# A change to a kernel

A Trainium2 kernel in raw Bass. Each change is traced through the code before it is run; then its result is given, and at the end why.

## The inputs

The reference program's inputs, by name, type and shape:

~~~text
x: float32 [4, 128, 128, 128]
L0_conv_ln0_g: float32 [128]
L0_conv_ln0_b: float32 [128]
L0_conv_ln1_g: float32 [128]
L0_conv_ln1_b: float32 [128]
L0_conv_ln2_g: float32 [128]
L0_conv_ln2_b: float32 [128]
L0_conv_W_out: float32 [128, 128]
L0_conv_W_whiten: float32 [128, 128]
L0_conv_W_key: float32 [512, 128]
L0_conv_W_recep: float32 [128, 128]
L0_conv_W_value: float32 [128, 512]
L0_ffn_gate_w: float32 [64, 128]
L0_ffn_gate_b: float32 [64]
L0_ffn_weight1: float32 [64, 129, 512]
L0_ffn_weight2: float32 [64, 513, 128]
~~~

## The kernel

This version passes the check below. Parts that the changes do not touch are left out, as marked.

~~~python
from contextlib import ExitStack
import concourse.bass as bass
from concourse import mybir
F32 = mybir.dt.float32
F32R = mybir.dt.float32r
U32 = mybir.dt.uint32
ALU = mybir.AluOpType
ACT = mybir.ActivationFunctionType
AX = mybir.AxisListType
P = 128
BATCH, TOKENS = 4, 128 * 128
HALF = 512
UNIT = 2 * HALF
GROUPS = UNIT // P
PAIR_UNITS = TOKENS // HALF
UNITS = BATCH // 2 * PAIR_UNITS
HID = 512
CHUNKS = HID // P
EXPERTS, TOPK, FFN = 64, 8, 512
FC = FFN // P
# ... lines 21 to 27 stand in the diff
for _name, _n in (("g0", P), ("b0", P), ("w_out", P), ("w_whiten", P), ("w_key", HID), ("w_recep", P),
                  ("w_value", HID), ("gate_w", EXPERTS), ("g1", 1), ("b1", 1), ("g2", 1), ("b2", 1),
                  ("gate_b", 1), ("ffn_b1", EXPERTS * FC), ("ffn_b2", EXPERTS)):
    COL[_name] = (_at, _at + _n)
    _at += _n
COLS = _at
# ... lines 34 to 40 stand in the diff
        def sb(name, shape, dt=F32):
            return ctx.enter_context(nc.sbuf_tensor(name, shape, dt))
        def sem(name):
            return ctx.enter_context(nc.semaphore(name))
        C = sb("constants", [P, COLS])
# ... lines 46 to 49 left out
        w_lo = sb("w_key_recep_lo", [P, HID + P], F32R)
        w_gate = sb("w_gate_centred", [P, EXPERTS])
        centre = sb("centre", [P, P])
        bias_kr = sb("bias_key_recep", [P, CHUNKS + 1])
        g_half = sb("minus_half", [P, 2 * TOPK])
# ... lines 55 to 77 stand in the diff
        sm = [sb(f"sums{n}", [P, GROUPS, 2]) for n in range(4)]
        df = [sb(f"diffs{n}", [P, GROUPS]) for n in range(4)]
        va = [sb(f"var{n}", [P, GROUPS]) for n in range(4)]
        neg_mean = [sb(f"neg_mean{n}", [P, GROUPS]) for n in range(2)] + [None, None]
        shift1 = sb("shift1", [P, GROUPS])
        rstd = [sb(f"rstd{n}", [P, GROUPS]) for n in range(4)]
        mx = sb("unit_max8", [P, 2, TOPK])
        mi = sb("unit_index8", [P, 2, TOPK], U32)
        neg = sb("unit_neg_max", [P, 2])
# ... lines 87 to 93 stand in the diff
        v8 = sb("top_values", [P, 2, TOPK])
        pos = sb("top_pos", [P, 2, TOPK], U32)
        posf = sb("top_pos_f", [P, 2, TOPK])
        seq = sb("top_token", [P, 2 * TOPK])
        rows_t = sb("row_parts", [P, 4, 2 * TOPK], U32)
# ... lines 99 to 110 left out
        g_rstd = sb("g_rstd", [P, 2 * TOPK])
        pooled = sb("pooled", [P, 2, 2, P])
        pooled_t = sb("pooled_chan", [P, BATCH, EXPERTS])
        hpre = sb("expert_pre", [P, 2, FC * FG * BATCH])
        hact = sb("expert_hidden", [P, 2, FC * FG * BATCH])
# ... lines 116 to 136 stand in the diff
        fold_mm, fold_raw, fold_bias, fold_ready = sem("fold_mm"), sem("fold_raw"), sem("fold_bias"), sem("fold_ready")
        iota_ready = sem("iota_ready")
        stats_ready = [sem(f"stats_ready{n}") for n in range(4)]
        ln_steps = [sem(f"ln_steps{n}") for n in range(4)]
        z_ready = [sem(f"z_ready{n}") for n in range(4)]
        t0_steps = sem("t0_steps")
        z1_turned, y1_ready, tanh_ready, silu_ready = sem("z1_turned"), sem("y1_ready"), sem("tanh_ready"), sem("silu_ready")
        att_done, t1_ready, res_ready = sem("att_done"), sem("t1_ready"), sem("res_ready")
        z2_turned, y2_ready, y2_lo_ready = sem("z2_turned"), sem("y2_ready"), sem("y2_lo_ready")
        fold_centre, fold_mm2, fold_lo = sem("fold_centre"), sem("fold_mm2"), sem("fold_lo")
        up_copied, up_turned, down_copied = sem("up_copied"), sem("up_turned"), sem("down_copied")
        recep_done, recep_ready = sem("recep_done"), sem("recep_ready")
        key_done, relu_done, value_done = sem("key_done"), sem("relu_done"), sem("value_done")
        sq_done = sem("sq_done")
        rk_ready, rk_turned, x1_ready = sem("rk_ready"), sem("rk_turned"), sem("x1_ready")
        z3_turned, tn_ready = sem("z3_turned"), sem("tn_ready")
        gate_done, lg_ready = sem("gate_done"), sem("lg_ready")
        max_ready, index_ready, neg_ready, exp_ready, cand_kept = (
            sem("max_ready"), sem("index_ready"), sem("neg_ready"), sem("exp_ready"), sem("cand_kept"))
        pick, negm_ready, emax_ready, den_ready = sem("pick"), sem("negm_ready"), sem("emax_ready"), sem("den_ready")
        rows_ready, gathered, probs_ready = sem("rows_ready"), sem("gathered"), sem("probs_ready")
        g_stats_ready, g_ln, pooling, pool_turned = sem("g_stats_ready"), sem("g_ln"), sem("pooling"), sem("pool_turned")
        pooled_ready, up_done, pre_ready, gelu_ready, down_done = (
            sem("pooled_ready"), sem("up_done"), sem("pre_ready"), sem("gelu_ready"), sem("down_done"))
        rowb_ready, row_turned, row_copied = sem("rowb_ready"), sem("row_turned"), sem("row_copied")
        ffnt_ready, ffn_turned, ffno_ready, added_done, final_ready, scattered = (
            sem("ffnt_ready"), sem("ffn_turned"), sem("ffno_ready"), sem("added_done"), sem("final_ready"), sem("scattered"))
# ... lines 164 to 201 stand in the diff
                    wait(sp, x1_ready, b)
# ... lines 203 to 216 stand in the diff
            tt(out=sums, in0=stat[:, :, 1:3], in1=stat[:, :, 4:6], op=ALU.add).then_inc(s, 1)
            tt(out=diff, in0=stat[:, :, 1], in1=stat[:, :, 4], op=ALU.subtract).then_inc(s, 1)
            base(2)
            tt(out=diff, in0=diff, in1=diff, op=ALU.mult).then_inc(s, 1)
            ts(var, sums[:, :, 1], scale / P, eps, ALU.mult, ALU.add).then_inc(s, 1)
            if neg_mu is not None:
                ts(neg_mu, sums[:, :, 0], -0.5, None, ALU.mult).then_inc(s, 1)
                n = 6
            base(3)
            tt(out=diff, in0=diff, in1=quarter, op=ALU.mult).then_inc(s, 1)
            base(n)
            tt(out=var, in0=var, in1=diff, op=ALU.add).then_inc(s, 1)
            base(n + 1)
            tt(out=rs, in0=var, in1=exponent, op=ALU.pow).then_inc(s, 1)
            if shift is not None:
                base(n + 2)
                tt(out=shift, in0=neg_mu, in1=rs, op=ALU.mult).then_inc(s, 1)
        @block.gpsimd
        def _(pool):
            def ln(n, u):
                wait(pool, stats_ready[n], u)
                wait(pool, z_ready[n], at(u, -1))
                ln_on_pool(pool, ln_steps[n], lambda k: wait(pool, ln_steps[n], u, LN_STEPS[n], k),
                           st[n][:, :, :], sm[n][:, :, :], df[n][:, :], va[n][:, :],
# ... lines 241 to 270 stand in the diff
                nc.gpsimd.memset(g_quarter[:, n, :], LN[n][0] / 4).then_inc(pool_const, 1)
            pool.wait_ge(pool_const, 4)
            nc.gpsimd.affine_select(out=ident[:, :], in_=ident[:, :], compare_op=ALU.not_equal, fill=1.0, base=0,
                                    pattern=[[-1, P]], channel_multiplier=1).then_inc(pool_const, 1)
            nc.gpsimd.iota(iota_i[:, 0, :], pattern=[[1, CAND]], base=0, channel_multiplier=0).then_inc(pool_const, 1)
            nc.gpsimd.iota(iota_i[:, 1, :], pattern=[[HALF, PAIR_UNITS], [0, TOPK]], base=0,
# ... lines 277 to 281 left out
            run_steps(pool, step)
            for par in range(2):
                pool.wait_ge(x1_stored[par], 16 * (UNITS // 2))
            for q in range(2):
                pool.wait_ge(rows_ready, q + 1)
                for k in range(TOPK):
                    nc.gpsimd.indirect_dma_start(
                        out=picked[:, q * TOPK + k, :], out_offset=None, in_=out.rearrange("u p (g c) -> (u p g) c", c=P),
                        in_offset=bass.IndirectOffsetOnAxis(ap=rows[:, q * TOPK + k:q * TOPK + k + 1], axis=0)
# ... lines 291 to 294 left out
            for q in range(2):
                pool.wait_ge(final_ready, q + 1)
                for k in range(TOPK):
                    if q or k:
                        pool.wait_ge(scattered, 16 * (q * TOPK + k))
                    nc.gpsimd.indirect_dma_start(
                        out=out.rearrange("u p (g c) -> (u p g) c", c=P),
                        out_offset=bass.IndirectOffsetOnAxis(ap=rows[:, q * TOPK + k:q * TOPK + k + 1], axis=0),
# ... lines 303 to 305 left out
        def _(act):
            def relu(i, ch):
                wait(act, key_done, i, CHUNKS, ch + 1)
                wait(act, value_done, at(i, -1), CHUNKS, ch + 1)
                nc.scalar.activation(hid[:, ch, :], kps[ch % 2][:, :], ACT.Relu,
                                     bias=bias_kr[:, ch:ch + 1]).then_inc(relu_done, 1)
            def square(i, ch):
# ... lines 313 to 345 stand in the diff
                    for g in range(GROUPS):
# ... lines 347 to 369 stand in the diff
            nc.scalar.activation(hid[:, 0, HID:HID + P], kps[0][:, HID:HID + P], ACT.Copy).then_inc(fold_raw, 1)
            nc.scalar.activation(hid[:, 1, 0:HID + P], kps[0][:, 0:HID + P], ACT.Identity,
                                 scale=col("g2")).then_inc(fold_raw, 1)
            nc.scalar.activation(w_out[:, :], col("w_out"), ACT.Copy, scale=0.5).then_inc(fold_ready, 1)
            act.wait_ge(fold_bias, 1)
            nc.scalar.activation(bias_kr[:, 0:CHUNKS], ms[:, 0:CHUNKS], ACT.Copy).then_inc(fold_ready, 1)
            nc.scalar.activation(bias_kr[:, CHUNKS:CHUNKS + 1], ms[:, CHUNKS:CHUNKS + 1], ACT.Copy,
                                 scale=0.5).then_inc(fold_ready, 1)
            act.wait_ge(fold_mm2, 1)
            nc.scalar.activation(w_kr[:, :], kps[1][:, 0:HID + P], ACT.Copy).then_inc(fold_ready, 1)
            nc.scalar.activation(w_hi[:, :], kps[1][:, 0:HID + P], ACT.Copy).then_inc(fold_ready, 1)
            nc.scalar.activation(w_gate[:, :], kv[:, 0:EXPERTS], ACT.Copy).then_inc(fold_ready, 1)
            act.wait_ge(fold_ready, 6)
            run_steps(act, step)
            act.wait_ge(cand_kept, 2 * UNITS)
            act.wait_ge(negm_ready, 1)
            for q in range(2):
                nc.scalar.activation(
                    e_max[:, q, :], cval[:, q * CAND:(q + 1) * CAND].rearrange("p (u k) -> p u k", k=TOPK)[:, :, 0],
                    ACT.Exp, bias=neg_m[:, q:q + 1]).then_inc(emax_ready, 1)
                nc.scalar.activation(prob[:, q, :], v8[:, q, :], ACT.Exp, bias=neg_m[:, q:q + 1]).then_inc(emax_ready, 1)
            for q in range(2):
                act.wait_ge(row_turned, q + 1)
                nc.scalar.activation(row_all[:, q, :], kps[q][:, :], ACT.Copy).then_inc(row_copied, 1)
            def copy_up(g):
# ... lines 395 to 397 left out
                nc.scalar.activation(up_sb[:, g % 2, :], kv[:, HALF * (g % 2):HALF * (g % 2 + 1)],
                                     ACT.Copy).then_inc(up_copied, 1)
            copy_up(0)
            for g in range(LOTS):
                if g + 1 < LOTS:
                    copy_up(g + 1)
                act.wait_ge(pre_ready, g + 1)
                if g >= 2:
                    act.wait_ge(down_done, g - 1)
                nc.scalar.activation(hact[:, g % 2, :], hpre[:, g % 2, :], ACT.Gelu).then_inc(gelu_ready, 1)
        @block.vector
        def _(dve):
            ts, tt, stt = nc.vector.tensor_scalar, nc.vector.tensor_tensor, nc.vector.scalar_tensor_tensor
            def stats(n, src, u):
                for g in range(GROUPS):
                    last = nc.vector.bn_stats(st[n][:, g, :], src[:, g, :])
# ... lines 414 to 483 stand in the diff
            tt(w_lo[:, :], w_kr[:, :], w_hi[:, :].bitcast(F32), ALU.subtract).then_inc(fold_lo, 1)
            run_steps(dve, step)
            count = [0]
            def then(ins):
# ... lines 488 to 490 left out
            dve.wait_ge(cand_kept, 2 * UNITS)
            dve.wait_ge(exp_ready, UNITS)
            dve.wait_ge(iota_ready, 1)
            then(ts(half_bit[:, :], half_bit[:, :], 6, 2, ALU.logical_shift_right, ALU.logical_shift_left))
# ... lines 495 to 498 left out
            ts(neg_m[:, :], v8[:, :, 0], -1.0, None, ALU.mult).then_inc(negm_ready, 1)
            nc.vector.max_index(pos[:, 0, :], v8[:, 0, :], vals[0])
            tt(idxs, idxs, iota_f[:, 1:2, :].to_broadcast([P, 2, CAND]), ALU.add)
            then(nc.vector.max_index(pos[:, 1, :], v8[:, 1, :], vals[1]))
            then(nc.vector.tensor_copy(posf[:, :, :], pos[:, :, :]))
            for q in range(2):
                for k in range(TOPK):
                    last = stt(out=junk2[q][:, k * CAND:(k + 1) * CAND], in0=iota_f[:, 0, :], scalar=posf[:, q, k:k + 1], in1=idxs[:, q, :],
                               op0=ALU.is_equal, op1=ALU.mult, accum_out=seq[:, q * TOPK + k:q * TOPK + k + 1])
# ... lines 508 to 510 left out
            ts(r[:, 1, :], r[:, 0, :], 9, 10, ALU.logical_shift_right, ALU.logical_shift_left)
            ts(r[:, 2, :], r[:, 0, :], P - 1, 3, ALU.bitwise_and, ALU.logical_shift_left)
            then(ts(r[:, 3, :], r[:, 0, :], 7, 3, ALU.logical_shift_right, ALU.bitwise_and))
            tt(r[:, 1, :], r[:, 1, :], r[:, 2, :], ALU.bitwise_or)
            then(tt(r[:, 3, :], r[:, 3, :], half_bit[:, :], ALU.bitwise_or))
            then(tt(r[:, 1, :], r[:, 1, :], r[:, 3, :], ALU.bitwise_or))
            for q in range(2):
                w = slice(q * TOPK, (q + 1) * TOPK)
                ts(rows[:, w], r[:, 1, w], q * 2 * TOKENS, None, ALU.bitwise_or).then_inc(rows_ready, 1)
            dve.wait_ge(rows_ready, 2)
            then(nc.vector.tensor_copy(rowsf[:, :], rows[:, :]))
            for q in range(2):
                dve.wait_ge(emax_ready, 2 * q + 2)
                then(stt(out=junk[:, q * PAIR_UNITS:(q + 1) * PAIR_UNITS], in0=e_max[:, q, :], scalar=1.0,
                         in1=csum[:, q * PAIR_UNITS:(q + 1) * PAIR_UNITS], op0=ALU.mult, op1=ALU.mult,
                         accum_out=den[:, q:q + 1]))
# ... lines 527 to 551 left out
            nc.vector.tensor_copy(pooled_t[:, :, :].rearrange("p b e -> p (b e)"), ms[:, 0:2 * P]).then_inc(pooled_ready, 1)
            def add_share(q, k):
                if k == 0:
                    dve.wait_ge(row_copied, q + 1)
                dst = part if k else share[:, q, :]
# ... lines 557 to 560 left out
            b1 = col("ffn_b1").rearrange("p (g e f) -> p g f e", g=LOTS, e=FG)
            for g in range(LOTS):
# ... lines 563 to 566 left out
                tt(hpre[:, g % 2, :].rearrange("p (f e b) -> p f e b", f=FC, e=FG),
                   kps[0][:, HALF * (g % 2):HALF * (g % 2 + 1)].rearrange("p (f e r) -> p f e r", f=FC, e=FG)[:, :, :, 0:BATCH],
                   b1[:, g, :, :][:, :, :, None].to_broadcast([P, FC, FG, BATCH]), ALU.add).then_inc(pre_ready, 1)
            half = LOTS // 2
            for n, src in enumerate((kps[1], ms)):
                dve.wait_ge(down_done, half * (n + 1))
                nc.vector.tensor_copy(down_sb[:, n * half:(n + 1) * half, :].rearrange("p g c -> p (g c)"),
                                      src[:, :]).then_inc(down_copied, 1)
            dve.wait_ge(ffn_turned, 1)
            for n, src in enumerate((kv, kps[0])):
                for b in range(BATCH):
                    last = tt(ffn_t[:, b, n * half * FG:(n + 1) * half * FG].rearrange("p (g e) -> p g e", e=FG),
                              src[:, :].rearrange("p (g e r) -> p g e r", e=FG, r=32)[:, :, :, b],
                              col("ffn_b2")[:, n * half * FG:(n + 1) * half * FG].rearrange("p (g e) -> p g e", e=FG),
                              ALU.add)
            last.then_inc(ffnt_ready, 1)
            dve.wait_ge(ffn_turned, 2)
            nc.vector.tensor_copy(ffn_o[:, :, :].rearrange("p q c -> p (q c)"), ms[:, 0:2 * P]).then_inc(ffno_ready, 1)
            for q in range(2):
                dve.wait_ge(added_done, q + 1)
                tt(final[:, q * TOPK:(q + 1) * TOPK, :].rearrange("p k c -> p (k c)"),
                   picked[:, q * TOPK:(q + 1) * TOPK, :].rearrange("p k c -> p (k c)"), kps[q][:, :],
                   ALU.add).then_inc(final_ready, 1)
        @block.tensor
        def _(pe):
            mm, turn = nc.tensor.matmul, nc.tensor.transpose
            def turn_all(src, done):
                for g in range(GROUPS):
                    last = turn(ms[:, g * P:(g + 1) * P], src(g), ident[:, :])
                last.then_inc(done, 1)
            def project(dst, i, w, first):
                for n, (wt, y) in enumerate(((w_hi, y2_hi), (w_lo, y2_hi), (w_hi, y2_lo))):
                    if first and n == 2:
                        wait(pe, y2_lo_ready, i)
                    for h in range(2):
                        last = mm(dst[:, h * HALF:(h + 1) * HALF], wt[:, w:w + P],
                                  y[:, i[0] % 2, h * HALF:(h + 1) * HALF], start=(n == 0), stop=(n == 2))
                return last
# ... lines 605 to 679 stand in the diff
            pe.wait_ge(fold_raw, 3)
            for ch in range(CHUNKS + 1):
                last = mm(ms[:, ch:ch + 1], hid[:, 0, ch * P:(ch + 1) * P], col("b2"), start=True, stop=True)
            last.then_inc(fold_bias, 1)
            pe.wait_ge(fold_centre, 1)
            mm(kps[1][:, 0:HID], centre[:, :], hid[:, 1, 0:HID], start=True, stop=True)
            mm(kps[1][:, HID:HID + P], centre[:, :], hid[:, 1, HID:HID + P], start=True, stop=True)
            mm(kv[:, 0:EXPERTS], centre[:, :], col("gate_w"), start=True, stop=True).then_inc(fold_mm2, 1)
            pe.wait_ge(fold_ready, 6)
            pe.wait_ge(fold_lo, 1)
            run_steps(pe, step)
            pe.wait_ge(rowb_ready, 1)
            for q in range(2):
                for k in range(TOPK):
                    last = turn(kps[q][:, k * P:(k + 1) * P], row_b[:, q * TOPK + k, :], ident[:, :])
                last.then_inc(row_turned, 1)
            pe.wait_ge(pooling, 1)
            for q in range(2):
                last = turn(ms[:, q * P:(q + 1) * P], pooled[:, q, 0, :], ident[:, :])
            last.then_inc(pool_turned, 1)
            pe.wait_ge(pooled_ready, 1)
            def up(g):
                pe.wait_ge(lot_loaded[g % RING], 16 * (g // RING + 1))
                if g >= 2:
# ... lines 704 to 710 stand in the diff
                pe.wait_ge(up_copied, g + 1)
                if g >= 2:
                    pe.wait_ge(pre_ready, g - 1)
                else:
                    pe.wait_ge(row_copied, 2)
                for f in range(FC):
                    o = HALF * (g % 2) + f * P
                    last = turn(kps[0][:, o:o + P], up_sb[:, g % 2, f * P:(f + 1) * P], ident[:, :])
                last.then_inc(up_turned, 1)
            def down(g):
                pe.wait_ge(gelu_ready, g + 1)
                dst, o = (kps[1], ms)[g // (LOTS // 2)], g % (LOTS // 2) * P
                for e in range(FG):
                    for f in range(FC):
# ... lines 725 to 731 stand in the diff
                    up(g)
                if 1 <= g <= LOTS:
                    turn_up(g - 1)
                if g >= 2:
                    down(g - 2)
            pe.wait_ge(pre_ready, LOTS)
            for n, dst in enumerate((kv, kps[0])):
                pe.wait_ge(down_copied, n + 1)
                for g in range(LOTS // 2):
                    last = turn(dst[:, g * P:(g + 1) * P], down_sb[:, n * (LOTS // 2) + g, :], ident[:, :])
            last.then_inc(ffn_turned, 1)
            pe.wait_ge(ffnt_ready, 1)
            for q in range(2):
                last = turn(ms[:, q * P:(q + 1) * P],
# ... lines 746 to 748 left out
            for q in range(2):
                for k in range(TOPK):
                    last = mm(kps[q][:, k * P:(k + 1) * P], share[:, q, k * P:(k + 1) * P], ffn_o[:, q, :],
                              start=True, stop=True)
                last.then_inc(added_done, 1)
def kernel(**inputs):
# ... lines 755 to 758 left out
    t = a["x"].reshape(2, 2, P, PAIR_UNITS, HALF // P, P).transpose(0, 3, 5, 1, 4, 2)
    x = np.ascontiguousarray(t).reshape(UNITS, P, GROUPS * P)
    c = np.empty((P, COLS), np.float32)
    parts = {
        "g0": np.broadcast_to(a["L0_conv_ln0_g"], (P, P)), "b0": np.broadcast_to(a["L0_conv_ln0_b"], (P, P)),
        "w_out": a["L0_conv_W_out"].T, "w_whiten": a["L0_conv_W_whiten"], "w_key": a["L0_conv_W_key"].T,
        "w_recep": a["L0_conv_W_recep"].T,
        "w_value": a["L0_conv_W_value"].T.reshape(CHUNKS, P, P).transpose(1, 0, 2).reshape(P, HID),
        "gate_w": a["L0_ffn_gate_w"].T, "g1": a["L0_conv_ln1_g"][:, None], "b1": a["L0_conv_ln1_b"][:, None],
        "g2": a["L0_conv_ln2_g"][:, None], "b2": a["L0_conv_ln2_b"][:, None],
        "gate_b": np.concatenate([a["L0_ffn_gate_b"]] * 2)[:, None],
        "ffn_b1": a["L0_ffn_weight1"][:, P, :].reshape(EXPERTS, FC, P).transpose(2, 0, 1).reshape(P, EXPERTS * FC),
        "ffn_b2": a["L0_ffn_weight2"][:, FFN, :].T,
    }
    for name, value in parts.items():
# ... lines 774 to 776 left out
    wff = np.concatenate([w1, w2.reshape(LOTS, P, FG * FFN)], axis=2)
# ... lines 778 to 785 left out
~~~

## The check

Each version is built for the chip and then run in the instruction-level simulator with its race detector on. The run must end, and the outputs must be finite and agree with the reference within bounds. A version can fail by a data race, a semaphore race, a deadlock, NaN or inf, wrong values, a read of memory that it has not written, or a refusal by the build. The simulator fills memory that was never written with NaN and refuses most reads of bytes that still belong to an earlier tile.

## Change 1, to the kernel above

~~~diff
--- before.py
+++ after.py
@@ -21,7 +21,8 @@
 FG = 4
 LOTS = EXPERTS // FG
 LOT = FG * (FFN + FC * P)
-RING = 3
+RING = 5
+RING_OWN = 3
 CAND = PAIR_UNITS * TOPK
 _at = 0
 COL = {}
@@ -34,7 +35,9 @@
 LN = {0: (1.0 + 1e-5, 1e-11), 1: (1.0, 1e-5), 2: (1.0, 1e-5), 3: (1.0, 1e-5)}
 MEAN = {0: True, 1: True, 2: False, 3: False}
 LN_STEPS = {0: 8, 1: 9, 2: 7, 3: 7}
-FIRST_LOOP, LAST_LOOP = 5, 60
+UNROLL = 4
+AHEAD, BEHIND = 4, 2
+FIRST_LOOP, LAST_LOOP = 5, 56
 def metaformer_kernel(nc, x, cst, wff, out):
     ctx = ExitStack()
     with ctx:
@@ -55,23 +58,22 @@
         g_quarter = sb("quarter_scale", [P, 2, 2 * TOPK])
         def col(name):
             return C[:, COL[name][0]:COL[name][1]]
-        xt = sb("x_tok", [P, 2, GROUPS, P])
-        z0 = sb("z0_tok", [P, GROUPS, P])
+        xt = sb("x_tok", [P, 4, GROUPS, P])
         t0 = sb("t0_tok", [P, 2, GROUPS, P])
         z1 = sb("z1_tok", [P, GROUPS, P])
-        y1 = sb("y1_chan", [P, UNIT])
-        sl = sb("silu_chan", [P, UNIT])
         t1 = sb("t1_tok", [P, GROUPS, P])
         res = sb("residual_tok", [P, 2, GROUPS, P])
-        z2 = sb("z2_tok", [P, GROUPS, P])
         y2_hi = sb("y2_chan_hi", [P, 2, UNIT], F32R)
         y2_lo = sb("y2_chan_lo", [P, 2, UNIT], F32R)
-        gate_r = sb("recep_tanh_chan", [P, UNIT])
         hid = sb("hidden", [P, CHUNKS, UNIT])
-        rk = sb("rkv_chan", [P, UNIT])
         x1 = sb("x1_tok", [P, 2, GROUPS, P])
-        z3 = sb("z3_tok", [P, GROUPS, P])
-        tn = sb("tn_chan", [P, UNIT])
+        work = sb("work", [P, 2 * LOT])
+        def tok(n):
+            return work[:, n * UNIT:(n + 1) * UNIT].rearrange("p (g c) -> p g c", c=P)
+        def chan(n):
+            return work[:, n * UNIT:(n + 1) * UNIT]
+        z0, z2, z3 = tok(0), tok(1), tok(2)
+        y1, sl, gate_r, rk, tn = chan(3), chan(4), chan(5), chan(6), chan(7)
         lg = sb("logits", [P, HALF])
         ex = sb("exp_scratch", [P, HALF])
         st = [sb(f"stats{n}", [P, GROUPS, 6]) for n in range(4)]
@@ -87,7 +89,8 @@
         cval = sb("cand_values", [P, UNITS * TOPK])
         cidx = sb("cand_index", [P, UNITS * TOPK])
         csum = sb("unit_exp_sums", [P, UNITS])
-        ring = sb("expert_weights", [P, RING, LOT])
+        own = sb("expert_weights", [P, RING_OWN, LOT])
+        ring = [own[:, n, :] for n in range(RING_OWN)] + [work[:, n * LOT:(n + 1) * LOT] for n in range(RING - RING_OWN)]
         iota_i = sb("iota_int", [P, 2, CAND], mybir.dt.int32)
         iota_f = sb("iota_pos_tile", [P, 2, CAND])
         half_bit = sb("half_bit", [P, 2 * TOPK], U32)
@@ -116,21 +119,21 @@
         ffn_t = sb("expert_out_chan", [P, BATCH, EXPERTS])
         ffn_o = sb("expert_out", [P, 2, P])
         junk = ex[:, 0:CAND]
-        junk2 = [t.rearrange("p a g c -> p (a g c)") for t in (xt[:, :, :, :], t0[:, :, :, :])]
+        junk2 = [t.rearrange("p a g c -> p (a g c)") for t in (xt[:, 2:4, :, :], t0[:, :, :, :])]
         picked = hid[:, 0:2, :].rearrange("p a (k c) -> p (a k) c", c=P)
         normed = hid[:, 2:4, :].rearrange("p a (k c) -> p (a k) c", c=P)
-        row_b = xt[:, :, :, :].rearrange("p a g c -> p (a g) c")
+        row_b = xt[:, 0:2, :, :].rearrange("p a g c -> p (a g) c")
         row_all = t0[:, :, :, :].rearrange("p a g c -> p a (g c)")
         share = res[:, :, :, :].rearrange("p a g c -> p a (g c)")
         part = t1[:, :, :].rearrange("p g c -> p (g c)")
         up_sb = z1[:, :, :].rearrange("p (a g) c -> p a (g c)", a=2)
-        down_sb = xt[:, :, :, :].rearrange("p a g c -> p (a g) c")
+        down_sb = xt[:, 2:4, :, :].rearrange("p a g c -> p (a g) c")
         final = x1[:, :, :, :].rearrange("p a g c -> p (a g) c")
         kps = [ctx.enter_context(nc.psum_tensor(f"key{n}", [P, UNIT], F32)) for n in range(2)]
         kv = ctx.enter_context(nc.psum_tensor("kv", [P, UNIT], F32))
         ms = ctx.enter_context(nc.psum_tensor("misc", [P, UNIT], F32))
         cst_loaded = sem("cst_loaded")
-        x_loaded = [sem("x_loaded0"), sem("x_loaded1")]
+        x_loaded = [sem(f"x_loaded{n}") for n in range(4)]
         x1_stored = [sem("x1_stored0"), sem("x1_stored1")]
         lot_loaded = [sem(f"lot_loaded{n}") for n in range(RING)]
         pool_const = sem("pool_const")
@@ -164,38 +167,38 @@
         def at(u, d):
             return (u[0] + d, u[1])
         def num(u):
-            return u[0] if u[1] is None else u[1] * 2 + u[0]
+            return u[0] if u[1] is None else u[1] * UNROLL + u[0]
         def real(u):
             return u[1] is not None or 0 <= u[0] < UNITS
         def wait(eng, s, u, per=1, k=None):
             v = per * u[0] + (per if k is None else k)
             if u[1] is not None:
-                eng.wait_ge(s, u[1] * (2 * per) + v)
+                eng.wait_ge(s, u[1] * (UNROLL * per) + v)
             elif v > 0:
                 eng.wait_ge(s, v)
-        def wait_dma(eng, s, u):
-            v = 16 * (u[0] // 2 + 1)
+        def wait_dma(eng, s, u, n):
+            v = 16 * (u[0] // n + 1)
             if u[1] is not None:
-                eng.wait_ge(s, u[1] * 16 + v)
+                eng.wait_ge(s, u[1] * (16 * UNROLL // n) + v)
             elif v > 0:
                 eng.wait_ge(s, v)
         def run_steps(eng, step):
-            for i in range(-3, FIRST_LOOP):
+            for i in range(-AHEAD, FIRST_LOOP):
                 step((i, None))
-            with eng.Fori(0, (LAST_LOOP - FIRST_LOOP + 1) // 2) as j:
-                step((FIRST_LOOP, j))
-                step((FIRST_LOOP + 1, j))
-            for i in range(LAST_LOOP + 1, UNITS + 2):
+            with eng.Fori(0, (LAST_LOOP - FIRST_LOOP + 1) // UNROLL) as j:
+                for n in range(UNROLL):
+                    step((FIRST_LOOP + n, j))
+            for i in range(LAST_LOOP + 1, UNITS + BEHIND):
                 step((i, None))
         block = ctx.enter_context(nc.Block())
         @block.sync
         def _(sp):
             def load_x(u):
                 if real(u):
-                    wait(sp, res_ready, at(u, -2))
-                    sp.dma_start(xt[:, u[0] % 2, :, :].rearrange("p g c -> p (g c)"),
+                    wait(sp, res_ready, at(u, -4))
+                    sp.dma_start(xt[:, u[0] % 4, :, :].rearrange("p g c -> p (g c)"),
                                  x[bass.ds(num(u), 1), :, :].rearrange("a p n -> (a p) n")
-                                 ).then_inc(x_loaded[u[0] % 2], 16)
+                                 ).then_inc(x_loaded[u[0] % 4], 16)
             def step(i):
                 b = at(i, -1)
                 if real(b):
@@ -203,14 +206,17 @@
                     sp.dma_start(out[bass.ds(num(b), 1), :, :].rearrange("a p n -> (a p) n"),
                                  x1[:, b[0] % 2, :, :].rearrange("p g c -> p (g c)")
                                  ).then_inc(x1_stored[b[0] % 2], 16)
-                load_x(at(i, 3))
+                load_x(at(i, 5))
             sp.dma_start(C[:, :], cst[:, :]).then_inc(cst_loaded, 16)
-            for n in range(RING):
-                sp.dma_start(ring[:, n, :], wff[n, :, :]).then_inc(lot_loaded[n], 16)
+            load_x((0, None))
+            for n in range(RING_OWN):
+                sp.dma_start(ring[n], wff[n, :, :]).then_inc(lot_loaded[n], 16)
             run_steps(sp, step)
-            for g in range(RING, LOTS):
-                sp.wait_ge(down_done, g - RING + 1)
-                sp.dma_start(ring[:, g % RING, :], wff[g, :, :]).then_inc(lot_loaded[g % RING], 16)
+            sp.wait_ge(index_ready, UNITS)
+            for g in range(RING_OWN, LOTS):
+                if g >= RING:
+                    sp.wait_ge(down_done, g - RING + 1)
+                sp.dma_start(ring[g % RING], wff[g, :, :]).then_inc(lot_loaded[g % RING], 16)
         def ln_on_pool(pool, s, base, stat, sums, diff, var, neg_mu, shift, rs, exponent, quarter, scale, eps):
             tt, ts = nc.gpsimd.tensor_tensor, nc.gpsimd.tensor_scalar
             n = 5
@@ -241,30 +247,29 @@
                            neg_mean[n][:, :] if MEAN[n] else None, shift1[:, :] if n == 1 else None, rstd[n][:, :],
                            g_half[:, 0:GROUPS], g_quarter[:, min(n, 1), 0:GROUPS], *LN[n])
             def step(i):
-                d, a, f, b, c = at(i, 3), at(i, 2), at(i, 1), at(i, -1), at(i, -2)
+                d, a, e, b, c = at(i, 4), at(i, 3), at(i, 1), at(i, -1), at(i, -2)
+                if real(e):
+                    ln(2, e)
                 if real(a):
                     wait(pool, z_ready[0], a)
                     wait(pool, t1_ready, at(a, -2))
-                    nc.gpsimd.tensor_tensor(out=z0[:, :, :], in0=z0[:, :, :],
-                                            in1=col("g0")[:, None, :].to_broadcast([P, GROUPS, P]),
+                    nc.gpsimd.tensor_tensor(out=z0, in0=z0, in1=col("g0")[:, None, :].to_broadcast([P, GROUPS, P]),
                                             op=ALU.mult).then_inc(t0_steps, 1)
                     wait(pool, t0_steps, a, 2, 1)
-                    nc.gpsimd.tensor_tensor(out=t0[:, a[0] % 2, :, :], in0=z0[:, :, :],
+                    nc.gpsimd.tensor_tensor(out=t0[:, a[0] % 2, :, :], in0=z0,
                                             in1=col("b0")[:, None, :].to_broadcast([P, GROUPS, P]),
                                             op=ALU.add).then_inc(t0_steps, 1)
+                if real(b):
+                    ln(3, b)
+                if real(a):
+                    ln(1, a)
+                if real(d):
+                    ln(0, d)
                 if real(c):
                     wait(pool, index_ready, c)
                     v = num(c) * TOPK
                     nc.gpsimd.tensor_copy(cval[:, bass.ds(v, TOPK)], mx[:, c[0] % 2, :]).then_inc(cand_kept, 1)
                     nc.gpsimd.tensor_copy(cidx[:, bass.ds(v, TOPK)], mi[:, c[0] % 2, :]).then_inc(cand_kept, 1)
-                if real(a):
-                    ln(1, a)
-                if real(b):
-                    ln(3, b)
-                if real(f):
-                    ln(2, f)
-                if real(d):
-                    ln(0, d)
             nc.gpsimd.memset(ident[:, :], 0.0).then_inc(pool_const, 1)
             nc.gpsimd.memset(g_half[:, :], -0.5).then_inc(pool_const, 1)
             for n in range(2):
@@ -313,33 +318,47 @@
                 wait(act, relu_done, i, CHUNKS, ch + 1)
                 nc.scalar.activation(hid[:, ch, :], hid[:, ch, :], ACT.Square).then_inc(sq_done, 1)
             def step(i):
-                a, f, b, c = at(i, 2), at(i, 1), at(i, -1), at(i, -2)
+                a, f, e, c = at(i, 3), at(i, 2), at(i, 1), at(i, -2)
                 if real(i):
                     relu(i, 0)
+                if real(c):
+                    wait(act, z3_turned, c)
+                    wait(act, gate_done, at(c, -1))
+                    nc.scalar.activation(tn, ms[:, :], ACT.Copy).then_inc(tn_ready, 1)
+                if real(i):
+                    square(i, 0)
+                    relu(i, 1)
+                    square(i, 1)
+                if real(e):
+                    wait(act, z2_turned, e)
+                    wait(act, recep_done, at(e, -2))
+                    wait(act, key_done, at(e, -2), CHUNKS)
+                    nc.scalar.activation(y2_hi[:, e[0] % 2, :], ms[:, :], ACT.Copy).then_inc(y2_ready, 1)
+                if real(i):
+                    relu(i, 2)
+                    square(i, 2)
                 if real(f):
                     wait(act, z1_turned, f)
                     wait(act, silu_ready, at(f, -1))
-                    nc.scalar.activation(y1[:, :], ms[:, :], ACT.Identity, bias=col("b1"),
+                    nc.scalar.activation(y1, ms[:, :], ACT.Identity, bias=col("b1"),
                                          scale=col("g1")).then_inc(y1_ready, 1)
                     wait(act, y1_ready, f)
                     wait(act, att_done, at(f, -1))
-                    nc.scalar.activation(sl[:, :], y1[:, :], ACT.Tanh, scale=0.5).then_inc(tanh_ready, 1)
-                if real(i):
-                    square(i, 0)
-                    relu(i, 1)
+                    nc.scalar.activation(sl, y1, ACT.Tanh, scale=0.5).then_inc(tanh_ready, 1)
+                if real(i):
+                    relu(i, 3)
+                if real(c):
+                    wait(act, gate_done, c)
+                    wait(act, index_ready, at(c, -1))
+                    wait(act, exp_ready, at(c, -1))
+                    nc.scalar.activation(lg[:, :], ms[:, 0:HALF], ACT.Identity,
+                                         bias=col("gate_b")).then_inc(lg_ready, 1)
+                if real(i):
+                    square(i, 3)
                     wait(act, recep_done, i)
                     wait(act, rk_ready, at(i, -1))
-                    nc.scalar.activation(gate_r[:, :], ms[:, :], ACT.Tanh, bias=bias_kr[:, CHUNKS:CHUNKS + 1],
+                    nc.scalar.activation(gate_r, ms[:, :], ACT.Tanh, bias=bias_kr[:, CHUNKS:CHUNKS + 1],
                                          scale=0.5).then_inc(recep_ready, 1)
-                    square(i, 1)
-                if real(c):
-                    wait(act, neg_ready, c)
-                    wait(act, exp_ready, at(c, -1))
-                    nc.scalar.activation(ex[:, :], lg[:, :], ACT.Exp, bias=neg[:, c[0] % 2:c[0] % 2 + 1],
-                                         accum_out=csum[:, bass.ds(num(c), 1)]).then_inc(exp_ready, 1)
-                if real(i):
-                    relu(i, 2)
-                    square(i, 2)
                 if real(a):
                     wait(act, z1_turned, at(a, -1))
                     wait(act, ln_steps[1], a, LN_STEPS[1])
@@ -347,23 +366,10 @@
                         last = nc.scalar.activation(z1[:, g, :], t0[:, a[0] % 2, g, :], ACT.Identity,
                                                     bias=shift1[:, g:g + 1], scale=rstd[1][:, g:g + 1])
                     last.then_inc(z_ready[1], 1)
-                if real(i):
-                    relu(i, 3)
-                    square(i, 3)
-                if real(b):
-                    wait(act, z3_turned, b)
-                    wait(act, gate_done, at(b, -1))
-                    nc.scalar.activation(tn[:, :], ms[:, :], ACT.Copy).then_inc(tn_ready, 1)
-                if real(f):
-                    wait(act, z2_turned, f)
-                    wait(act, key_done, at(f, -2), CHUNKS)
-                    nc.scalar.activation(y2_hi[:, f[0] % 2, :], ms[:, :], ACT.Copy).then_inc(y2_ready, 1)
-                if real(b):
-                    wait(act, gate_done, b)
-                    wait(act, index_ready, at(b, -1))
-                    wait(act, exp_ready, at(b, -1))
-                    nc.scalar.activation(lg[:, :], ms[:, 0:HALF], ACT.Identity,
-                                         bias=col("gate_b")).then_inc(lg_ready, 1)
+                if real(c):
+                    wait(act, neg_ready, c)
+                    nc.scalar.activation(ex[:, :], lg[:, :], ACT.Exp, bias=neg[:, c[0] % 2:c[0] % 2 + 1],
+                                         accum_out=csum[:, bass.ds(num(c), 1)]).then_inc(exp_ready, 1)
             act.wait_ge(cst_loaded, 16)
             act.wait_ge(fold_mm, 1)
             nc.scalar.activation(hid[:, 0, 0:HID], kps[0][:, 0:HID], ACT.Copy).then_inc(fold_raw, 1)
@@ -414,70 +420,70 @@
                 last.then_inc(stats_ready[n], 1)
             def scale_rows(n, dst, src, u):
                 wait(dve, ln_steps[n], u, LN_STEPS[n])
-                tt(dst[:, :, :], src[:, :, :], rstd[n][:, :, None].to_broadcast([P, GROUPS, P]),
+                tt(dst, src, rstd[n][:, :, None].to_broadcast([P, GROUPS, P]),
                    ALU.mult).then_inc(z_ready[n], 1)
             def flat(t):
                 return t.rearrange("p g c -> p (g c)")
             def step(i):
-                d, a, f, b, c = at(i, 3), at(i, 2), at(i, 1), at(i, -1), at(i, -2)
+                d, a, f, e, b, c = at(i, 4), at(i, 3), at(i, 2), at(i, 1), at(i, -1), at(i, -2)
+                if real(b):
+                    wait(dve, value_done, b, CHUNKS)
+                    wait(dve, recep_ready, b)
+                    wait(dve, rk_turned, at(b, -1))
+                    stt(out=rk, in0=gate_r, scalar=1.0, in1=kv[:, :], op0=ALU.add,
+                        op1=ALU.mult).then_inc(rk_ready, 1)
                 if real(a):
                     wait(dve, ln_steps[0], a, LN_STEPS[0])
                     wait(dve, t0_steps, at(a, -1), 2)
                     for g in range(GROUPS):
-                        last = ts(z0[:, g, :], xt[:, a[0] % 2, g, :], neg_mean[0][:, g:g + 1],
+                        last = ts(z0[:, g, :], xt[:, a[0] % 4, g, :], neg_mean[0][:, g:g + 1],
                                   rstd[0][:, g:g + 1], ALU.add, ALU.mult)
                     last.then_inc(z_ready[0], 1)
+                if real(e):
+                    wait(dve, z2_turned, at(e, -1))
+                    scale_rows(2, z2, t1[:, :, :], e)
+                if real(b):
+                    wait(dve, rk_turned, b)
+                    wait_dma(dve, x1_stored[b[0] % 2], at(b, -2), 2)
+                    tt(flat(x1[:, b[0] % 2, :, :]), flat(res[:, b[0] % 2, :, :]), ms[:, :],
+                       ALU.add).then_inc(x1_ready, 1)
+                    wait(dve, x1_ready, b)
+                    stats(3, x1[:, b[0] % 2, :, :], b)
+                if real(e):
+                    wait(dve, y2_ready, e)
+                    wait(dve, recep_done, at(e, -2))
+                    tt(y2_lo[:, e[0] % 2, :], ms[:, :], y2_hi[:, e[0] % 2, :].bitcast(F32),
+                       ALU.subtract).then_inc(y2_lo_ready, 1)
+                if real(a):
+                    wait(dve, t0_steps, a, 2)
+                    stats(1, t0[:, a[0] % 2, :, :], a)
+                if real(e):
+                    stt(out=flat(res[:, e[0] % 2, :, :]), in0=flat(t1[:, :, :]), scalar=2.0,
+                        in1=flat(xt[:, e[0] % 4, :, :]), op0=ALU.mult, op1=ALU.add).then_inc(res_ready, 1)
+                if real(b):
+                    wait(dve, z3_turned, at(b, -1))
+                    scale_rows(3, z3, x1[:, b[0] % 2, :, :], b)
+                if real(f):
+                    wait(dve, tanh_ready, f)
+                    stt(out=sl, in0=sl, scalar=1.0, in1=y1, op0=ALU.add, op1=ALU.mult).then_inc(silu_ready, 1)
                 if real(c):
                     wait(dve, cand_kept, at(c, -2), 2)
                     wait(dve, exp_ready, at(c, -2))
                     wait(dve, lg_ready, c)
-                if real(b):
-                    wait(dve, value_done, b, CHUNKS)
-                    wait(dve, recep_ready, b)
-                    wait(dve, rk_turned, at(b, -1))
-                    stt(out=rk[:, :], in0=gate_r[:, :], scalar=1.0, in1=kv[:, :], op0=ALU.add,
-                        op1=ALU.mult).then_inc(rk_ready, 1)
+                if real(d):
+                    wait_dma(dve, x_loaded[d[0] % 4], d, 4)
+                    stats(0, xt[:, d[0] % 4, :, :], d)
                 if real(c):
                     nc.vector.max(mx[:, c[0] % 2, :], lg[:, :]).then_inc(max_ready, 1)
                     wait(dve, max_ready, c)
                     ts(neg[:, c[0] % 2:c[0] % 2 + 1], mx[:, c[0] % 2, 0:1], -1.0, None, ALU.mult).then_inc(neg_ready, 1)
                     nc.vector.max_index(mi[:, c[0] % 2, :], mx[:, c[0] % 2, :], lg[:, :]).then_inc(index_ready, 1)
                 if real(f):
-                    wait(dve, tanh_ready, f)
-                    stt(out=sl[:, :], in0=sl[:, :], scalar=1.0, in1=y1[:, :], op0=ALU.add,
-                        op1=ALU.mult).then_inc(silu_ready, 1)
-                if real(a):
-                    wait(dve, t0_steps, a, 2)
-                    stats(1, t0[:, a[0] % 2, :, :], a)
-                if real(b):
-                    wait(dve, rk_turned, b)
-                    wait_dma(dve, x1_stored[b[0] % 2], at(b, -2))
-                    tt(flat(x1[:, b[0] % 2, :, :]), flat(res[:, b[0] % 2, :, :]), ms[:, :],
-                       ALU.add).then_inc(x1_ready, 1)
-                    wait(dve, x1_ready, b)
-                    stats(3, x1[:, b[0] % 2, :, :], b)
-                if real(f):
                     wait(dve, att_done, f)
                     wait(dve, res_ready, at(f, -1))
                     tt(flat(t1[:, :, :]), flat(t0[:, f[0] % 2, :, :]), ms[:, :], ALU.add).then_inc(t1_ready, 1)
                     wait(dve, t1_ready, f)
                     stats(2, t1, f)
-                    stt(out=flat(res[:, f[0] % 2, :, :]), in0=flat(t1[:, :, :]), scalar=2.0,
-                        in1=flat(xt[:, f[0] % 2, :, :]), op0=ALU.mult, op1=ALU.add).then_inc(res_ready, 1)
-                if real(b):
-                    wait(dve, z3_turned, at(b, -1))
-                    scale_rows(3, z3, x1[:, b[0] % 2, :, :], b)
-                if real(f):
-                    wait(dve, z2_turned, at(f, -1))
-                    scale_rows(2, z2, t1, f)
-                if real(d):
-                    wait_dma(dve, x_loaded[d[0] % 2], d)
-                    stats(0, xt[:, d[0] % 2, :, :], d)
-                if real(f):
-                    wait(dve, y2_ready, f)
-                    wait(dve, key_done, at(f, -2), CHUNKS)
-                    tt(y2_lo[:, f[0] % 2, :], ms[:, :], y2_hi[:, f[0] % 2, :].bitcast(F32),
-                       ALU.subtract).then_inc(y2_lo_ready, 1)
             dve.wait_ge(pool_const, 5)
             ts(centre[:, :], ident[:, :], -1.0 / P, None, ALU.add).then_inc(fold_centre, 1)
             dve.wait_ge(fold_ready, 5)
@@ -605,75 +611,71 @@
             def key(i, ch):
                 wait(pe, relu_done, i, CHUNKS, ch - 1)
                 project(kps[ch % 2], i, ch * P, ch == 0).then_inc(key_done, 1)
-            def value(i, ch):
+            def value(i, ch, halves=(0, 1)):
                 wait(pe, sq_done, i, CHUNKS, ch + 1)
                 if ch == 0:
                     wait(pe, rk_ready, at(i, -1))
-                for h in range(2):
+                for h in halves:
                     last = mm(kv[:, h * HALF:(h + 1) * HALF], col("w_value")[:, ch * P:(ch + 1) * P],
                               hid[:, ch, h * HALF:(h + 1) * HALF], start=(ch == 0), stop=(ch == CHUNKS - 1))
-                last.then_inc(value_done, 1)
+                if halves[-1] == 1:
+                    last.then_inc(value_done, 1)
+            def wait_first(*turns):
+                for s, u in turns:
+                    if real(u):
+                        wait(pe, s, u)
+                        return
             def step(i):
-                f, b = at(i, 1), at(i, -1)
-                m, fr, bk = real(i), real(f), real(b)
-                if m:
+                f, e, b, c = at(i, 2), at(i, 1), at(i, -1), at(i, -2)
+                if real(i):
                     wait(pe, y2_ready, i)
                     key(i, 0)
-                if fr:
+                if real(c):
+                    wait(pe, z_ready[3], c)
+                    wait_first((t1_ready, at(f, -1)), (recep_ready, at(i, -1)), (lg_ready, at(c, -1)))
+                    turn_all(lambda g: z3[:, g, :], z3_turned)
+                if real(i):
+                    key(i, 1)
+                if real(b):
+                    wait(pe, rk_ready, b)
+                    wait_first((tn_ready, c), (t1_ready, at(f, -1)))
+                    turn_all(lambda g: rk[:, g * P:(g + 1) * P], rk_turned)
+                if real(i):
+                    value(i, 0)
+                if real(e):
+                    wait(pe, z_ready[2], e)
+                    wait_first((x1_ready, b), (t1_ready, at(f, -1)))
+                    turn_all(lambda g: z2[:, g, :], z2_turned)
+                if real(i):
+                    key(i, 2)
+                    value(i, 1)
+                if real(f):
                     wait(pe, z_ready[1], f)
-                    wait(pe, lg_ready, at(i, -2))
+                    wait_first((y2_lo_ready, e))
                     turn_all(lambda g: z1[:, g, :], z1_turned)
-                if m:
-                    key(i, 1)
-                    if fr:
-                        wait(pe, y1_ready, f)
-                    else:
-                        wait(pe, lg_ready, at(i, -2))
+                if real(i):
+                    key(i, 3)
+                if real(c):
+                    wait(pe, tn_ready, c)
+                    wait_first((y1_ready, f), (y2_lo_ready, e), (x1_ready, b))
+                    for h in range(2):
+                        last = mm(ms[h * EXPERTS:(h + 1) * EXPERTS, 0:HALF], w_gate[:, :],
+                                  tn[:, h * HALF:(h + 1) * HALF], start=True, stop=True)
+                    last.then_inc(gate_done, 1)
+                if real(i):
+                    value(i, 2, (0,))
+                    wait_first((lg_ready, c), (y1_ready, f))
                     project(ms, i, HID, False).then_inc(recep_done, 1)
-                    value(i, 0)
-                if bk:
-                    wait(pe, rk_ready, b)
-                    if m:
-                        wait(pe, recep_ready, i)
-                    else:
-                        wait(pe, lg_ready, at(i, -2))
-                    turn_all(lambda g: rk[:, g * P:(g + 1) * P], rk_turned)
-                if m:
-                    key(i, 2)
-                if fr:
+                    value(i, 2, (1,))
+                if real(f):
                     wait(pe, silu_ready, f)
-                    if bk:
-                        wait(pe, x1_ready, b)
-                    elif m:
-                        wait(pe, recep_ready, i)
+                    wait_first((recep_ready, i), (y1_ready, f))
                     for g in range(GROUPS):
                         last = mm(ms[:, g * P:(g + 1) * P], sl[:, g * P:(g + 1) * P], w_out[:, :],
                                   start=True, stop=True)
                     last.then_inc(att_done, 1)
-                if m:
-                    value(i, 1)
-                    key(i, 3)
-                    value(i, 2)
-                if bk:
-                    wait(pe, z_ready[3], b)
-                    if fr:
-                        wait(pe, t1_ready, f)
-                    turn_all(lambda g: z3[:, g, :], z3_turned)
-                if m:
+                if real(i):
                     value(i, 3)
-                if fr:
-                    wait(pe, z_ready[2], f)
-                    if bk:
-                        wait(pe, tn_ready, b)
-                    turn_all(lambda g: z2[:, g, :], z2_turned)
-                if bk:
-                    wait(pe, tn_ready, b)
-                    if fr:
-                        wait(pe, y2_lo_ready, f)
-                    for h in range(2):
-                        last = mm(ms[h * EXPERTS:(h + 1) * EXPERTS, 0:HALF], w_gate[:, :],
-                                  tn[:, h * HALF:(h + 1) * HALF], start=True, stop=True)
-                    last.then_inc(gate_done, 1)
             pe.wait_ge(cst_loaded, 16)
             mm(kps[0][:, 0:HID], col("w_whiten"), col("w_key"), start=True, stop=True)
             mm(kps[0][:, HID:HID + P], col("w_whiten"), col("w_recep"), start=True, stop=True).then_inc(fold_mm, 1)
@@ -704,7 +706,7 @@
                     pe.wait_ge(up_copied, g - 1)
                 for e in range(FG):
                     last = mm(kv[32 * e:32 * e + BATCH, HALF * (g % 2):HALF * (g % 2 + 1)],
-                              pooled_t[:, :, g * FG + e], ring[:, g % RING, e * FFN:(e + 1) * FFN],
+                              pooled_t[:, :, g * FG + e], ring[g % RING][:, e * FFN:(e + 1) * FFN],
                               start=True, stop=True)
                 last.then_inc(up_done, 1)
             def turn_up(g):
@@ -725,7 +727,7 @@
                         w = FG * FFN + (e * FC + f) * P
                         last = mm(dst[32 * e:32 * e + BATCH, o:o + P],
                                   hact[:, g % 2, (f * FG + e) * BATCH:(f * FG + e + 1) * BATCH],
-                                  ring[:, g % RING, w:w + P], start=(f == 0), stop=(f == FC - 1))
+                                  ring[g % RING][:, w:w + P], start=(f == 0), stop=(f == FC - 1))
                 last.then_inc(down_done, 1)
             for g in range(LOTS + 2):
                 if g < LOTS:
~~~

### Trace

1. The diff, in order.
   - RING goes 3 to 5, with RING_OWN = 3.
   - UNROLL = 4, AHEAD/BEHIND = 4/2, LAST_LOOP = 56.
   - `xt` has four slots. Eight buffers become views of `work`, and weight slots 3 and 4 lie over it.
   - `junk2`, `row_b` and `down_sb` take halves of `xt`.
   - There are four `x_loaded` and five `lot_loaded` semaphores.
   - `num`, `wait` and `wait_dma` are rescaled.
   - SP loads five units ahead, and lots 3 onward wait on `index_ready`.
   - The Pool, ACT, DVE and PE steps are reordered. z1 moves to i+3, silu/att to i+2, z2/y2/res to i+1, and z3-turn/tn/gate to i-2.
   - PE guards `ms` with `wait_first`, and `value(i, 2)` is split.

2. Trips. UNITS is 64. The prologue runs -4..4, the loop has 52/4 = 13 trips over 5..56, and the tail runs 57..65. In the loop `load_x` reaches 61 at most and c is at least 3, so `real` returning true is right. Multiples of 4 keep `u[0] % 4` and `u[0] % 2`. For x loads, unit 9 at d[0]=9, j=0 gives 16*3 = 48, the third load of slot 1. For stores the factor is 16*4//2 = 32 per trip, two stores per slot. Both agree.

3. Space and views. LOT = 4*(512+512) = 4096 floats and `work` is 8192, exactly eight views of 1024. Eight 4 KiB buffers leave and 32 KiB returns. `xt` adds 8 KiB. The printed buffers come to roughly 197 KiB against about 208 usable; the left-out ones cannot be added. `junk2[0]` is 2048 floats, 8*CAND. `down_sb` is 16 rows of 128. Both fit.

4. Can a DMA into `work` overtake a reader? SP executes `sp.wait_ge(index_ready, UNITS)` first. Index 63 follows lg 63, gate 63 (reads tn), tn, z3 turn, x1, rk turn, rk (reads gate_r), value and key, y2, z2 turn, t1, att (sl), silu (y1) and t0 (z0). Every last access to the eight views is in that chain. Closed.

5. Weight slots. g=3 and g=4 fill slots 3 and 4 for the first time, and PE waits for 16*(3//5+1) = 16. g=5 waits `down_done` 1, refills slot 0, and PE waits for 32. g=15 waits 11, which frees lot 10 in slot 0, and PE waits for 64. No second load of a slot is in flight with a first.

6. `ms` on PE in a middle step: z3(c), rk(b), z2(e), z1(f), gate(c), recep(i), att(f). The guards are t1(f-1), tn(c), x1(b), y2_lo(e), y1(f), lg(c), recep_ready(i). Each is the last reader of the preceding content; y2_lo itself waits on ACT's `y2_ready`. So two engines never share the bank in steady state.

7. `ms` at the edges.
   - i=-2: z1(0) has no predecessor but the fold, closed by `fold_ready` 6. att(0) picks y1(0).
   - i=-1: z2(0) picks t1(0).
   - i=1: rk(0) picks t1(2), the att of step 0.
   - i=0: recep picks y1(2).
   - i=62: z3(60) picks t1(63), and gate picks y2_lo(63).
   - i=63: z3 picks recep_ready 62, and gate picks x1(62).
   - i=64: z3 picks recep_ready 63.
   - i=65: z3(63) picks lg 62, and gate has only its `tn_ready` 63, whose copy was the last reader.
   All are covered.

8. `kps`, `kv`, `hid`. key(i,0) waits relu_done 4i-1, which is relu(i-1,2), the last reader of kps[0]. key(i,1) waits 4i. value(i,0) waits rk_ready(i-1) before overwriting `kv`. The split value(i,2) increments only on half 1, so four increments per unit remain, and relu(i+1,2) waits for the third. The halves are separate banks, and recep between them writes `ms`, not `kv`, so it does not disturb accumulation.

9. y2 slots. e overwrites unit i-1. ACT waits recep_done(e-2) and key_done(e-2); DVE waits recep_done(e-2) and `y2_ready`, which carries the key wait. Closed.

10. Does stats1(a) on DVE overwrite `st[1]` while Pool still reads unit a-1? The `tanh_ready` wait now comes after it. DVE does wait t0_steps(a), though. Pool issues t0(a) after ln1(a-1), inside which `base(2)` waits for both operations that read `stat`. The order is carried by semaphore. For the others, DVE waits ln0(a) before stats0(a+1), ln2(e) before stats2(f), and ln3 in the preceding step.

11. Other reuse. Pool's t0(a) waits t1_ready(a-2), which follows att, z1 turn and ACT's read of t0. z0 waits t0_steps(a-1). z1 waits z1_turned(a-1). `xt` slot u waits res_ready(u-4), the last read. res(e) and x1(b) share a slot, and x1 comes first on DVE with `x1_ready` waited. t1(f) waits res_ready(e). exp(c) lost its wait on exp(c-1), but lg(c) on the same engine still has it. `mx` and `neg` keep the c-2 waits.

12. Is there a cycle? Step i on DVE: rk(b) needs the last step's value; z2(e) needs Pool ln2(e), whose stats are from the last step; x1 needs the rk turn, issued before PE waits x1. y2_lo needs ACT after square 1, which needs key 1. stats1(a) needs Pool t0(a), fed by z0 earlier and t1(i+1). z3 needs ln3 and the early z3 turn. silu needs ACT tanh after square 2, whose key 2 precedes PE's z1 turn. att needs silu and recep_ready; recep_ready needs square 3 and lg, after key 3 and gate. t1 comes last on DVE. ACT's z1(a) needs ln1, and exp needs neg, which precedes t1. Everything points backwards. The prologue holds too: unit 0 is loaded before the lots, stats0 at -4, z0 at -3, z1 turn at -2, z2 at -1, key at 0.

13. Epilogue. `row_b` takes slots 0:2 and `junk2[0]`/`down_sb` take 2:4, all after DVE's final waits. The left-out lines that write `row_b` are not judged.

14. Nothing unordered was found. The riskiest new access is the load of lots 3 and 4 over `work`, closed by `sp.wait_ge(index_ready, UNITS)`. Next is the moved stats1, closed through `t0_steps`. A pass is expected.

Verdict before the run: it passes the check (chance of passing: 85 in 100).

### Result

The version passed the check.

## Why change 1 passed

A near version failed with a data race:

~~~text
PsumBankConflict: PSUM bank conflict (core 0): PE WRITE(misc) and the earlier Activation READ(misc) both use PSUM bank 6, partitions 0-31, and nothing orders them: the earlier instruction is Activation instruction #1477 and engine PE is only synchronized with Activation instructions through #1476.
Prior Instruction I-2482 : ACT Activation wait:S[exp_ready]>=62 out=[dt.float32@logits_set:[[512, 128], [1, 512]]] in=[dt.float32@misc_set:[[1024, 128], [1, 512]], dt.float32@constants_set+1732:[[2053, 128], [1, 1]], 1, 0] func=ActivationFunctionType.Identity  update:S[lg_ready]++1
[cut]
~~~

From that version to this one (the hunks that bear on the fault; 5 others are left out):

~~~diff
--- before.py
+++ after.py
@@ -621,4 +621,9 @@
                 if halves[-1] == 1:
                     last.then_inc(value_done, 1)
+            def wait_first(*turns):
+                for s, u in turns:
+                    if real(u):
+                        wait(pe, s, u)
+                        return
             def step(i):
                 f, e, b, c = at(i, 2), at(i, 1), at(i, -1), at(i, -2)
@@ -628,8 +633,5 @@
                 if real(c):
                     wait(pe, z_ready[3], c)
-                    if real(at(f, -1)):
-                        wait(pe, t1_ready, at(f, -1))
-                    else:
-                        wait(pe, recep_ready, (min(i[0] - 1, UNITS - 1), i[1]))
+                    wait_first((t1_ready, at(f, -1)), (recep_ready, at(i, -1)), (lg_ready, at(c, -1)))
                     turn_all(lambda g: z3[:, g, :], z3_turned)
                 if real(i):
~~~

The riskiest edge is the last z3 turn, in step i=65 with c=63. PE overwrites `ms`, whose last content was gate(62), read by ACT into `lg` in step 64.

The passing line is `wait_first((t1_ready, at(f, -1)), (recep_ready, at(i, -1)), (lg_ready, at(c, -1)))`. Unit 66 and unit 64 are not real, so it falls to lg(62), a wait for `lg_ready` at 63.

The near version had only two branches. With `at(f, -1)` not real it waited `recep_ready` for `min(i[0] - 1, UNITS - 1)` = 63. That recep belongs to step 63 and says nothing about ACT's read in step 64.

The message fits. The prior instruction waits `exp_ready` >= 62 and increments `lg_ready`. Since lg(c) waits `exp_ready` at c, this is lg(62). It reads 512 columns of `misc`, bank 6, and PE was synchronized one ACT instruction short. That PE's write is the z3 turn is likely, not named. In steps 63 and 64 recep 62 and 63 really are the last users before z3, so only step 65 broke.

The deciding rule, in the message and in the Trainium skill's PSUM page, is that two engines on one bank and quadrant must be ordered.

On a chip. No chip run of this version is shown, and a pass in the simulator leaves that open.

The trace in hindsight. The forecast was right. Step 7 decided it: "i=65: z3(63) picks lg 62" is the very guard the near version lacked.

Step 1 is false in "z2/y2/res to i+1": these already ran at i+1 through `f = at(i, 1)`; only the name became `e`.

Step 3 is false in "roughly 197 KiB": the printed buffers recount to about 192 KiB, constants at 2053 columns included. Its total left out unprinted buffers; the build's acceptance settles that doubt.

Step 13 rested on left-out lines for the writers of `row_b`; the pass reports no race there in the simulator. The counts in steps 2, 5, 8 and 9 hold on recount.

To carry over. When a software pipeline's stages are shifted and one PSUM buffer passes between them, check in each drain step that the guard names the last real reader, not an older stage whose count is already met.
